# A change to a kernel

A Trainium2 kernel in raw Bass. Each change is traced through the code before it is run; then its result is given, and at the end why.

## The inputs

From the reference program:

~~~python
kernel_name = 'mk_seq_preln_d1_jaxref_r4_0dbe1c'
_drawn_inputs = setup_inputs
def setup_inputs(seed: int=0):
    np.random.seed(seed)
    _w = jnp.asarray
    def _L0_attn_setup():
        import jax, jax.numpy as jnp
        import numpy as np
        import math
        D_MODEL = 256
        NUM_HEADS = 16
        HEAD = D_MODEL // NUM_HEADS
        EPS = 1e-05
        def _layernorm(x, w, b):
            mean = jnp.mean(x, axis=-1, keepdims=True)
            var = jnp.var(x, axis=-1, keepdims=True)
            return (x - mean) * w / jnp.sqrt(var + EPS) + b
        key = jax.random.key(seed)
        ks = jax.random.split(key, 5)
        x = jax.random.normal(ks[0], (2, 512, D_MODEL), dtype=jnp.float32)
        wq = jax.random.uniform(ks[1], (NUM_HEADS, D_MODEL, HEAD), dtype=jnp.float32) * 0.02
        wk = jax.random.uniform(ks[2], (NUM_HEADS, D_MODEL, HEAD), dtype=jnp.float32) * 0.02
        wv = jax.random.uniform(ks[3], (NUM_HEADS, D_MODEL, HEAD), dtype=jnp.float32) * 0.02
        wo = jax.random.uniform(ks[4], (D_MODEL, D_MODEL), dtype=jnp.float32) * 0.02
        ln_w = jnp.ones((D_MODEL,), dtype=jnp.float32)
        ln_b = jnp.zeros((D_MODEL,), dtype=jnp.float32)
        return {'x': x, 'ln_w': ln_w, 'ln_b': ln_b, 'wq': wq, 'wk': wk, 'wv': wv, 'wo': wo}
    _L0_attn_in = _L0_attn_setup()
    def _L0_ffn_setup():
        import jax, jax.numpy as jnp
        import numpy as np
        B, T, E, C, H, G = (2, 512, 8, 256, 512, 16)
        key = jax.random.key(seed)
        ks = jax.random.split(key, 7)
        return {'hidden_states': jax.random.normal(ks[0], (B, T, C), jnp.float32), 'w_red': jax.random.normal(ks[1], (C, G), jnp.float32) * 0.02, 'wg': jax.random.normal(ks[2], (E, G), jnp.float32), 'W1': jax.random.normal(ks[3], (E, C, H), jnp.float32) * 0.02, 'b1': jax.random.normal(ks[4], (E, H), jnp.float32) * 0.02, 'W2': jax.random.normal(ks[5], (E, H, C), jnp.float32) * 0.02, 'b2': jax.random.normal(ks[6], (E, C), jnp.float32) * 0.02}
    _L0_ffn_in = _L0_ffn_setup()
    _d = {'L0_attn_x': _L0_attn_in['x'], 'L0_attn_ln_w': _L0_attn_in['ln_w'], 'L0_attn_ln_b': _L0_attn_in['ln_b'], 'L0_attn_wq': _L0_attn_in['wq'], 'L0_attn_wk': _L0_attn_in['wk'], 'L0_attn_wv': _L0_attn_in['wv'], 'L0_attn_wo': _L0_attn_in['wo'], 'L0_ffn_w_red': _L0_ffn_in['w_red'], 'L0_ffn_wg': _L0_ffn_in['wg'], 'L0_ffn_W1': _L0_ffn_in['W1'], 'L0_ffn_b1': _L0_ffn_in['b1'], 'L0_ffn_W2': _L0_ffn_in['W2'], 'L0_ffn_b2': _L0_ffn_in['b2']}
    _x0 = _d['L0_attn_x']
    _d['L0_attn_x'] = jax.random.normal(jax.random.fold_in(jax.random.key(seed), 1), (8, 1024, 256), dtype=_x0.dtype)
    del _x0
    return _d
def setup_inputs(seed=0):
    import zlib
    import numpy as np
    out = dict(_drawn_inputs(seed))
    spreads = {'L0_attn_ln_w': (1.0, 0.6), 'L0_attn_ln_b': (0.0, 0.404)}
    factors = {'L0_attn_wq': 8.0,
     'L0_attn_wk': 8.0,
     'L0_attn_wv': 8.0,
     'L0_attn_wo': 8.0,
     'L0_ffn_w_red': 7.83,
     'L0_ffn_wg': 7.818,
     'L0_ffn_W1': 7.767,
     'L0_ffn_b1': 64.0,
     'L0_ffn_W2': 7.547,
     'L0_ffn_b2': 200.0}
    for name, (base, spread) in spreads.items():
        noise = np.random.default_rng([zlib.crc32(name.encode()), seed]).standard_normal(out[name].shape)
        drawn = base * np.exp(spread * noise) if base else spread * noise
        out[name] = jnp.asarray(drawn.astype(out[name].dtype))
    for name, factor in factors.items():
        out[name] = (out[name] * factor).astype(out[name].dtype)
    return out
~~~

## The kernel

This version passes the check below. Parts that the changes do not touch are left out, as marked.

~~~python
from contextlib import ExitStack
import concourse.bass as bass
from concourse import mybir
P = 128
F32 = mybir.dt.float32
BF16 = mybir.dt.bfloat16
I32 = mybir.dt.int32
U32 = mybir.dt.uint32
ALU = mybir.AluOpType
ACT = mybir.ActivationFunctionType
X = mybir.AxisListType.X
B, S, D = 8, 1024, 256
H, HD = 16, 16
NTOK = B * S
DK = D // P
E, FF, RED = 8, 512, 16
FK = FF // P
EPS = 1e-5
CH = 512
CT = CH // P
NCH = NTOK // CH
PARTS = 3
GH = 4
GROUPS = B * H // GH
PAIRS = GROUPS // 2
# ... lines 26 to 28 left out
KROWS = 6 * HD
MROWS = KROWS + PARTS
MASK = -1e30
REGION = NTOK + P
ROWW = D + 4
TILES = NTOK // P + E
NOWHERE = NTOK + P
def lin(i, u, n, k, q=0):
    return i * (n * k) + (u * k + q)
def wait(eng, sem, value):
    if isinstance(value, int) and value <= 0:
        return
    eng.wait_ge(sem, value)
def wait_alone(eng, sem, value, passed):
    wait(eng, sem, value)
    if not isinstance(value, int):
        eng.sem_inc(passed, 1)
def build(nc, x, ln_w, ln_b, wq, wk, wv, wo, w_red, wg, W1, b1, W2, b2, out):
# ... lines 47 to 49 left out
    xz_dram = nc.dram_tensor("xz_dram", (NCH, CH, D), F32, kind="Internal").ap()
    attn_dram = nc.dram_tensor("attn_dram", (PAIRS, S, P), F32, kind="Internal").ap()
    dealt = nc.dram_tensor("dealt", (E * REGION + P, ROWW), F32, kind="Internal").ap()
    with ExitStack() as ctx:
        def sb(name, shape, dt=F32):
            return ctx.enter_context(nc.sbuf_tensor(name, shape, dt))
        def sem(name):
            return ctx.enter_context(nc.semaphore(name))
        psum = ctx.enter_context(nc.psum_tensor("psum", [P, 8, 512], F32))
        c = dict(
            ident=sb("ident", [P, P]), identb=sb("identb", [P, P], BF16),
# ... lines 61 to 75 left out
        mlp(nc, psum, c["ident"], s_weights, w1, w2, b1s, b2s, tile_row, tile_expert, dealt, out)
def projections(nc, psum, c, s_wo, x, ln_w, ln_b, wq, wk, wv, wo, w_red, wg,
                qparts, kparts, vrows, xz_dram):
    with ExitStack() as ctx:
        def sb(name, shape, dt=F32):
            return ctx.enter_context(nc.sbuf_tensor(name, shape, dt))
        def sem(name):
            return ctx.enter_context(nc.semaphore(name))
        ident, identb, mask, below, ones = c["ident"], c["identb"], c["mask"], c["below"], c["ones"]
        lnw, lnb, minus_half = c["lnw"], c["lnb"], c["minus_half"]
# ... lines 86 to 89 left out
        xz = sb("xz", [P, 2, CT, D])
# ... lines 91 to 94 left out
        stats = sb("stats", [P, CT, 6])
        mv = sb("mv", [P, 2, 2, CT, 2])
        ve = sb("ve", [P, 2, 2, CT])
# ... lines 98 to 108 left out
        var_ready, rstd_ready, ve_ready = sem("var_ready"), sem("rstd_ready"), sem("ve_ready")
        stats_ready, z_ready, yn_ready = sem("stats_ready"), sem("z_ready"), sem("yn_ready")
# ... lines 111 to 119 left out
        N2 = NCH // 2
# ... lines 121 to 125 left out
            def chunk(i, u, last=False):
                wait(sp, xz_ready, lin(i, u, 2, 1, 1))
                sp.dma_start(xz_dram[bass.ds(lin(i, u, 2, 1), 1)].rearrange("o (t p) d -> p (o t) d", p=P),
                             xz[:, u]).then_inc(xz_out[u], 16)
                if not last:
                    load_x(i + 1, u)
                for m in range(4):
                    wait(sp, part3, lin(i, u, 2, 4, m + 1))
                    dst = (qparts if m < 2 else kparts)[:, bass.ds(i + (m % 2) * B, 1), :, u * CH:(u + 1) * CH]
                    sp.dma_start(dst.rearrange("a o p n -> p (o a) n"), parts[:, u, m]).then_inc(parts_out[u], 16)
                wait(sp, v_copied, lin(i, u, 2, 2, 2))
                for half in range(2):
                    dst = vrows[bass.ds(i + half * B, 1), u * CH:(u + 1) * CH]
                    sp.dma_start(dst.rearrange("o (t p) n -> p (o t) n", p=P),
                                 vsb[:, u, :, half * 8:half * 8 + 8, :].rearrange("p t h w -> p t (h w)")
                                 ).then_inc(v_out[u], 16)
# ... lines 142 to 176 left out
            def chunk(i, u):
                for norm in range(2):
                    wait_alone(pool, var_ready, lin(i, u, 2, 2, norm + 1), passed)
                    pool.tensor_scalar(ve[:, u, norm], mv[:, u, norm, :, 1], EPS, None, ALU.add).then_inc(ve_ready, 1)
                    wait(pool, ve_ready, lin(i, u, 2, 2, norm + 1))
                    pool.tensor_tensor(rstd[:, u, norm], ve[:, u, norm], minus_half[:, :], ALU.pow).then_inc(rstd_ready, 1)
                wait(pool, xz_out[u], lin(i, 0, 1, 16))
                wait(pool, z_ready, lin(i, u, 2, 1, 1))
                pool.tensor_tensor(xz[:, u], xt[:, u], z[:, u], ALU.add).then_inc(xz_ready, 1)
# ... lines 186 to 209 left out
            dve.tensor_copy(c["wr"][:, :, :], psum[:, 2, 0:DK * E].rearrange("p (k e) -> p k e", k=DK)
                            ).then_inc(s_rc, 1)
# ... lines 212 to 309 left out
        def _(pe):
# ... lines 311 to 316 left out
            last.then_inc(s_rp, 1)
# ... lines 318 to 320 left out
            last.then_inc(s_rp, 1)
            pe.wait_ge(s_rc, 7)
            def turn(i, u):
                wait(pe, yn_ready, lin(i, u, 2, 1, 1))
                wait(pe, yT_ready, lin(i, u, 2, 1))
                for k in range(DK):
                    for t in range(CT):
                        last = pe.transpose(psum[:, 6 + k, t * P:(t + 1) * P], yn[:, u, t, k * P:(k + 1) * P],
                                            ident[:, :])
                last.then_inc(turned, 1)
            def project(i, u):
                wait(pe, yT_ready, lin(i, u, 2, 1, 1))
                for m in range(4):
                    wait(pe, rest_ready, lin(i, u, 2, 4, m - 3))
                    for k in range(DK):
                        last = pe.matmul(psum[:, m], wqkv[:, m // 2, k, (m % 2) * P:(m % 2 + 1) * P],
                                         yT[:, u, k], start=(k == 0), stop=(k == DK - 1))
                    last.then_inc(qk_ready, 1)
                for t in range(CT):
                    if t % 2 == 0:
                        wait(pe, v_copied, lin(i, u, 2, 2, t // 2 - 1))
                    for k in range(DK):
                        last = pe.matmul(psum[:, 4 + t // 2, (t % 2) * D:(t % 2 + 1) * D],
                                         yT[:, u, k, t * P:(t + 1) * P], wqkv[:, 2, k],
                                         start=(k == 0), stop=(k == DK - 1))
                    if t % 2:
                        last.then_inc(v_ready, 1)
# ... lines 348 to 351 left out
            with pe.Fori(1, N2) as i:
# ... lines 353 to 355 left out
                turn(i, 1)
            project(N2 - 1, 1)
# ... lines 358 to 373 stand in the diff
    with ExitStack() as ctx:
        def sb(name, shape, dt=F32):
            return ctx.enter_context(nc.sbuf_tensor(name, shape, dt))
        def sem(name):
            return ctx.enter_context(nc.semaphore(name))
        ident, identb, mask = c["ident"], c["identb"], c["mask"]
        qst = sb("qst", [P, GU, 2, GH, CH], BF16)
        kst = sb("kst", [P, GU, GH, S], BF16)
        vst = sb("vst", [P, 2, ST, GH * VW])
        pT = sb("pT", [P, 3, GH, CH])
# ... lines 384 to 394 left out
        filled, drained = sem("filled"), sem("drained")
        m_split, m_chain = sem("m_split"), sem("m_chain")
        st_ready, exp_done, masked, pv_done = sem("st_ready"), sem("exp_done"), sem("masked"), sem("pv_done")
# ... lines 398 to 410 stand in the diff
                group(0, g)
            with eng.Fori(1, NG - 1) as i:
                for g in range(GU):
                    group(i, g)
            for g in range(GU):
                group(NG - 1, g, last=(g == GU - 1))
        @block.sync
        def _(sp):
            def load_stack(i, g):
                i, g = i + g // GU, g % GU
                pair, h0 = lin(i, g // 2, 2, 1), (g % 2) * GH * HD
                heads = slice(h0, h0 + GH * HD)
                row = 0
                for part, times in Q_ROWS:
                    for k in range(times):
                        for half in range(2):
                            src = qparts[part, bass.ds(pair, 1), heads, half * CH:(half + 1) * CH].rearrange(
                                "o (h e) n -> e (o h) n", e=HD)
                            sp.dma_start(qst[row + k * HD:row + (k + 1) * HD, g, half], src).then_inc(stack_in[g], 16)
                        src = kparts[k, bass.ds(pair, 1), heads].rearrange("o (h e) n -> e (o h) n", e=HD)
                        sp.dma_start(kst[row + k * HD:row + (k + 1) * HD, g], src).then_inc(stack_in[g], 16)
                    row += times * HD
            def load_v(i, g):
                i, g = i + g // GU, g % GU
                src = vrows[bass.ds(lin(i, g // 2, 2, 1), 1), :, (g % 2) * GH * VW:(g % 2 + 1) * GH * VW]
                sp.dma_start(vst[:, g % 2], src.rearrange("o (t p) n -> p (o t) n", p=P)).then_inc(v_in[g % 2], 16)
            def load_max(i, g, half):
                wait(sp, m_split, lin(i, g, GU, 2, half + 1))
                for part in range(PARTS):
                    row = KROWS + part
# ... lines 441 to 447 stand in the diff
                             attn[:, buf]).then_inc(attn_out[buf], 16)
            def group(i, g, last=False):
                wait(sp, pv_done, lin(i, g, GU, NU))
                if not last:
# ... lines 452 to 459 left out
            sp.wait_ge(s_ones, 1)
# ... lines 461 to 466 left out
            for buf in range(2):
                sp.wait_ge(attn_out[buf], 16 * NG)
        @block.gpsimd
        def _(pool):
            passed = sem("pool_passed7")
            pool.memset(kst[96:MROWS], 1.0).then_inc(s_ones, 1)
            def group(i, g, last=False):
                diagonal = 0
# ... lines 475 to 481 stand in the diff
                    diagonal += 1
            over_groups(pool, group)
        @block.scalar
        def _(act):
            def evacuate(i, g, half):
# ... lines 487 to 502 stand in the diff
                          W1.rearrange("e (k p) f -> p e k f", p=P)).then_inc(s_weights, 16)
            act.dma_start(w2[:, :].rearrange("p (e k f) -> p e k f", e=E, k=FK),
# ... lines 505 to 507 left out
            act.dma_start(b2s[:, :], b2.rearrange("(o e) f -> o (e f)", o=1).broadcast_to([P, E * D])
# ... lines 509 to 512 left out
        def _(dve):
            def largest(g, k, buf, count):
                tile, h0, n = ITEMS[k]
                cols = (tile + 1) * P
                wait(dve, filled, count)
# ... lines 518 to 526 left out
                dve.tensor_reduce(dst, src, X, ALU.max, negate=True).then_inc(drained, 1)
            def split_max(i, g, half, buf, count):
                wait(dve, filled, count)
# ... lines 530 to 534 left out
                dve.tensor_tensor(mrest[:, :], turned, p1, ALU.subtract).then_inc(drained, 1)
                wait(dve, drained, count)
                dve.tensor_copy(p2, mrest[:, :]).then_inc(m_chain, 1)
                wait(dve, m_chain, lin(i, g, GU, 4, 2 * half + 2))
                dve.tensor_tensor(p3, mrest[:, :], p2, ALU.subtract).then_inc(m_split, 1)
            def normalise(i, g, half, buf, count):
                wait(dve, filled, count)
# ... lines 542 to 545 left out
                dve.reciprocal(rsum[:, half], src[:, :, :, HD]).then_inc(rsum_ready, 1)
                wait(dve, rsum_ready, lin(i, g, GU, 2, half + 2))
                dst = attn[:, (g4 // 2) % 2, half * CT:(half + 1) * CT, (g4 % 2) * GH * HD:(g4 % 2 + 1) * GH * HD]
                dve.tensor_tensor(dst.rearrange("p t (h d) -> p t h d", h=GH), src[:, :, :, 0:HD],
                                  rsum[:, half].rearrange("p t (h o) -> p t h o", o=1).broadcast_to([P, CT, GH, HD]),
                                  ALU.mult).then_inc(drained, 1)
            def drain(i, g, entry, buf, count):
                if entry in ("m0", "m1"):
                    split_max(i, g, int(entry[1]), buf, count)
                elif entry in ("o0", "o1"):
                    normalise(i, g, int(entry[1]), buf, count)
                else:
# ... lines 558 to 569 stand in the diff
            over_groups(dve, group)
            normalise(NG - 1, GU - 1, 1, END % 2, at(NG - 1, GU - 1, END - len(FIRST)))
        @block.tensor
        def _(pe):
            def first_pass(g, k, buf):
                tile, h0, n = ITEMS[k]
                b = g % GU
                cols = (tile + 1) * P
                buf = psum[:, 2 * buf:2 * buf + 2].rearrange("p b n -> p (b n)")
                for a in range(n):
                    h = h0 + a
                    at0 = a * cols if tile < 2 else a * 512
                    q = qst[0:KROWS, b, tile // CT, h, (tile % CT) * P:(tile % CT + 1) * P]
                    for t0 in range(0, cols, 512):
                        t1 = min(cols, t0 + 512)
                        pe.matmul(buf[:, at0 + t0:at0 + t1], q, kst[0:KROWS, b, h, t0:t1], start=True,
                                  stop=(t1 < cols), skip_group_check=True)
                    mm = pe.matmul(buf[:, at0 + cols - P:at0 + cols], identb[:, :], mask[:, :], start=False,
# ... lines 588 to 600 stand in the diff
                        mm = pe.transpose(psum[:, 2 * buf, t * P:(t + 1) * P], oT[:, int(entry[1]), t * P:(t + 1) * P],
                                          ident[:, :])
# ... lines 603 to 617 stand in the diff
                if n == 0:
                    wait(pe, v_in[g % 2], lin(i, g // 2, 2, 16, 16))
                if j == 0:
                    wait(pe, oT_ready, lin(i, g, GU, 2, half))
# ... lines 622 to 628 stand in the diff
                                   skip_group_check=True)
# ... lines 630 to 646 stand in the diff
            over_groups(pe, group)
            weigh(NG - 1, GU - 1, NU - 1)
            fill(NG - 1, GU - 1, "o1", END % 2, at(NG - 1, GU - 1, END - len(FIRST)))
def routing(nc, psum, c, s_wo, attn_dram, xz_dram, dealt, tile_row, tile_expert):
    with ExitStack() as ctx:
        def sb(name, shape, dt=F32):
            return ctx.enter_context(nc.sbuf_tensor(name, shape, dt))
# ... lines 654 to 663 stand in the diff
        mv = sb("mv_r", [P, 2, CT, 2])
        ve = sb("ve_r", [P, 2, CT])
# ... lines 666 to 668 left out
        expsum = sb("expsum", [P, CT])
        order = sb("order", [P, CT, E])
        first = sb("first", [P, CT, E])
# ... lines 672 to 678 stand in the diff
        slot8 = sb("slot8", [P, E], I32)
# ... lines 680 to 693 left out
        at_in = [sem(f"at_in{u}") for u in range(2)]
        xz_in = [sem(f"xz_in{u}") for u in range(2)]
        s_init = sem("s_init")
        a_turned, aT_ready, wo_ready, x1_ready = sem("a_turned"), sem("aT_ready"), sem("wo_ready"), sem("x1_ready")
        stats_ready, var_ready, rstd_ready, ve_ready = (
            sem("stats_ready2"), sem("var_ready2"), sem("rstd_ready2"), sem("ve_ready2"))
        h_ready, h_turned, hT_ready = sem("h_ready"), sem("h_turned"), sem("hT_ready")
# ... lines 701 to 727 stand in the diff
        @block.gpsimd
        def _(pool):
            passed = sem("pool_passed13")
# ... lines 731 to 745 left out
            pool.memset(nobody[:, :], 0.0).then_inc(s_init, 1)
# ... lines 747 to 837 stand in the diff
                    for before in range(t):
                        pe.matmul(psum[:, 7, t * E:(t + 1) * E], ones[:, :], chosen[:, before], start=False,
                                  stop=True, skip_group_check=True)
                for t in range(CT):
# ... lines 842 to 910 stand in the diff
                dve.tensor_scalar(token[:, :], token[:, :], float(CH), None, ALU.add)
# ... lines 912 to 928 stand in the diff
                done += 1
                ins.then_inc(step, 1)
                dve.wait_ge(step, done)
            dve.wait_ge(slot_ready, NCH)
            dve.tensor_tensor(slot8[:, :], counts[:, :], lane8[:, :], ALU.add).then_inc(s_tail, 1)
# ... lines 934 to 950 left out
def mlp(nc, psum, ident, s_weights, w1, w2, b1s, b2s, tile_row, tile_expert, dealt, out):
    with ExitStack() as ctx:
        def sb(name, shape, dt=F32):
            return ctx.enter_context(nc.sbuf_tensor(name, shape, dt))
        def sem(name):
            return ctx.enter_context(nc.semaphore(name))
        TU = 8
        NT = TILES // TU
        rows = sb("rows_m", [P, TU, ROWW])
        hn = sb("hn_m", [P, 2, D])
        hT = sb("hT_m", [P, 2, DK, P])
# ... lines 962 to 964 left out
        o1 = sb("o1", [P, 2, D])
        orow = sb("orow", [P, TU, D])
        token = sb("token_m", [P, TU, 1], I32)
        row_in = [sem(f"row_in{u}") for u in range(TU)]
        h_ready, h_turned, hT_ready = sem("h_ready3"), sem("h_turned3"), sem("hT_ready3")
# ... lines 970 to 972 left out
        sent = [sem(f"sent_m{u}") for u in range(TU)]
# ... lines 974 to 987 left out
        def _(sp):
            def tile(i, u):
                wait(sp, orow_ready, lin(i, u, TU, 1, 1 - TU))
                row = entry(sp, tile_row, i, u, E * REGION)
                sp.dma_start(rows[:, u], dealt[bass.ds(row, P), :]).then_inc(row_in[u], 16)
            over_tiles(sp, tile)
        @block.gpsimd
        def _(pool):
            passed = sem("pool_passed19")
# ... lines 997 to 1007 left out
            def normed(i, u):
                if beyond(i, u):
                    return
                n, u4 = lin(i, u, TU, 1), u % TU
                wait(dve, row_in[u4], lin(i + u // TU, 0, 1, 16, 16))
                wait(dve, h_turned, n - 1)
                dve.tensor_scalar(hn[:, u % 2], rows[:, u4, 0:D], rows[:, u4, D + 2:D + 3], rows[:, u4, D + 3:D + 4],
                                  ALU.subtract, ALU.mult).then_inc(h_ready, 1)
# ... lines 1016 to 1077 left out
            def turn_h(i, u):
                if beyond(i, u):
                    return
                n = lin(i, u, TU, 1)
                wait(pe, h_ready, n + 1)
                wait(pe, hT_ready, n - 1)
                for k in range(DK):
                    mm = pe.transpose(psum[:, u % 2, k * P:(k + 1) * P], hn[:, u % 2, k * P:(k + 1) * P], ident[:, :])
                mm.then_inc(h_turned, 1)
# ... lines 1087 to 1133 left out
~~~

## The check

Each version is built for the chip and then run in the instruction-level simulator with its race detector on. The run must end, and the outputs must be finite and agree with the reference within bounds. A version can fail by a data race, a semaphore race, a deadlock, NaN or inf, wrong values, a read of memory that it has not written, or a refusal by the build. The simulator fills memory that was never written with NaN and refuses most reads of bytes that still belong to an earlier tile.

## Change 1, to the kernel above

~~~diff
--- before.py
+++ after.py
@@ -358,16 +358,34 @@
 UNITS = [(0, j) for j in range(4)] + [(1, j) for j in range(8)]
 ITEMS = [(0, 0, 4), (1, 0, 4)] + [(i, h, 2) for i in (2, 3) for h in (0, 2)] + [
     (i, h, 1) for i in range(4, 8) for h in range(4)]
-ROTATION = [[20, 21], ["o1", "m1"], [], [], [0, 1, 2], [3, 4, 5], ["o0", 6, 7], [8, 9, 10], [11, 12, "m0"],
-            [13, 14, 15], [16, 17], [18, 19]]
-OWN = 4
-ENTRIES = sum(len(r) for r in ROTATION)
-FIRST = [0, 1, 2, 3, 4, 5, 6, "m0"] + list(range(7, 20))
-assert ENTRIES % 2 == 0
 NU = len(UNITS)
+EVACUATE = 14, 3
 SB = 3
 GU = 4
 NG = GROUPS // GU
+def columns(c, j):
+    return CH - max(0, j - 4 * c) * P
+STEPS = []
+for _n, _unit in enumerate(UNITS):
+    _heads = {4: [1] * 4, 3: [1] * 4, 2: [2, 1, 1] if _n < 4 else [2, 2], 1: [4]}[columns(*_unit) // P]
+    STEPS += [(_n, sum(_heads[:_k]), _nh) for _k, _nh in enumerate(_heads)]
+NS = len(STEPS)
+assert NS % SB == 0
+def steps_to(n):
+    return len([1 for step in STEPS if step[0] <= n])
+WEIGH = [steps_to(n) - 1 for n in range(NU)]
+ROTATION = {0: [20], 2: [21], 5: ["o1"], 7: ["m1"],
+            11: [0], 12: [1], 13: [2], 15: [3], 16: [4], 17: [5], 19: ["o0"], 20: [6], 21: ["m0"], 22: [7],
+            23: [8], 24: [9], 25: [10], 26: [11], 27: [12], 29: [13], 30: [14], 31: [15], 33: [16], 34: [17],
+            36: [18], 37: [19]}
+ORDER = [(s, e) for s in sorted(ROTATION) for e in ROTATION[s]]
+NAMES = [e for _, e in ORDER]
+ENTRIES = len(ORDER)
+OWN = NAMES.index(0)
+FIRST = [e for e in NAMES[OWN:] if e != "o0"]
+assert ENTRIES % 2 == 0
+for _m, _items in (("m0", range(6)), ("m1", range(6, 22))):
+    assert all((NAMES.index(_m) - OWN) % ENTRIES >= (NAMES.index(_k) - OWN) % ENTRIES + 2 for _k in _items)
 def columns(c, j):
     return CH - max(0, j - 4 * c) * P
 def attention(nc, psum, c, qparts, kparts, vrows, attn_dram, experts, resident, s_weights):
@@ -398,13 +416,11 @@
         oT_ready, rsum_ready = sem("oT_ready"), sem("rsum_ready")
         def at(i, g, pos):
             return lin(i, g, GU, ENTRIES, len(FIRST) + pos + 1)
-        def owner(n, entry):
+        def owner(entry):
             if entry == "o1":
                 return -1
-            return 0 if entry == "o0" or n < OWN else 1
-        END = len(FIRST) + len([e for n, r in enumerate(ROTATION) for e in r if owner(n, e) < 1])
-        def position(entry):
-            return sum(ROTATION, []).index(entry)
+            return 0 if entry == "o0" or NAMES.index(entry) < OWN else 1
+        END = len(FIRST) + len([e for e in NAMES if owner(e) < 1])
         block = ctx.enter_context(nc.Block())
         def over_groups(eng, group):
             for g in range(GU):
@@ -441,7 +457,7 @@
                     sp.dma_start(qst[row:row + 1, g % GU, half].rearrange("o h (t n) -> o (h t) n", n=P),
                                  mparts[:, half, part]).then_inc(m_in[half], 16)
             def store(i, g, count=None):
-                wait(sp, drained, at(i, g, position("o1")) if count is None else count)
+                wait(sp, drained, at(i, g, NAMES.index("o1")) if count is None else count)
                 pair = lin(i, g // 2, 2, 1, -1)
                 buf = (g // 2 + 1) % 2
                 sp.dma_start(attn_dram[bass.ds(pair, 1)].rearrange("o (t p) n -> p (o t) n", p=P),
@@ -475,7 +491,7 @@
                 for n, (half, j) in enumerate(UNITS):
                     if j < 4 * half:
                         continue
-                    wait_alone(pool, exp_done, lin(i, g, GU, NU * GH, (n + 1) * GH), passed)
+                    wait_alone(pool, exp_done, lin(i, g, GU, NS, steps_to(n)), passed)
                     part = pT[:, n % 3, :, 0:P]
                     pool.affine_select(out=part, in_=part, compare_op=ALU.is_ge, fill=0.0, base=0,
                                        pattern=[[0, GH], [1, P]], channel_multiplier=-1).then_inc(masked, 1)
@@ -487,16 +503,17 @@
                 wait(act, pv_done, lin(i, g, GU, NU, 4 + 8 * half))
                 act.activation(oT[:, half], psum[:, 7], ACT.Copy).then_inc(oT_ready, 1)
             def group(i, g, last=False):
-                for n, (half, j) in enumerate(UNITS):
-                    cols = columns(half, j)
-                    wait(act, pv_done, lin(i, g, GU, NU, n - 2))
-                    for h in range(GH):
-                        wait(act, st_ready, lin(i, g, GU, NU * GH, n * GH + h + 1))
-                        act.activation(pT[:, n % 3, h, 0:cols], psum[:, 4 + (n * GH + h) % SB, 0:cols], ACT.Exp,
-                                       scale=HD ** -0.5).then_inc(exp_done, 1)
-                    if n == 0 and not (isinstance(i, int) and i * GU + g == 0):
+                for s, (n, h0, nh) in enumerate(STEPS):
+                    cols = columns(*UNITS[n])
+                    if h0 == 0:
+                        wait(act, pv_done, lin(i, g, GU, NU, n - 2))
+                    wait(act, st_ready, lin(i, g, GU, NS, s + 1))
+                    act.activation(pT[:, n % 3, h0:h0 + nh, 0:cols],
+                                   psum[:, 4 + s % SB, 0:nh * cols].rearrange("p (h n) -> p h n", h=nh), ACT.Exp,
+                                   scale=HD ** -0.5).then_inc(exp_done, 1)
+                    if s == EVACUATE[1] and not (isinstance(i, int) and i * GU + g == 0):
                         evacuate(i, g - 1, 1)
-                    if n == 4:
+                    if s == EVACUATE[0]:
                         evacuate(i, g, 0)
             (W1, b1, W2, b2), (w1, b1s, w2, b2s) = experts, resident
             act.dma_start(w1[:, :].rearrange("p (e k f) -> p e k f", e=E, k=DK),
@@ -558,12 +575,10 @@
                     largest(g, entry, buf, count)
             def group(i, g, last=False):
                 pos = 0
-                for n in range(NU):
-                    for entry in ROTATION[n]:
-                        ahead = owner(n, entry)
-                        if not (last and ahead > 0):
-                            drain(i, g + ahead, entry, (len(FIRST) + pos) % 2, at(i, g, pos))
-                            pos += 1
+                for entry in NAMES:
+                    if not (last and owner(entry) > 0):
+                        drain(i, g + owner(entry), entry, (len(FIRST) + pos) % 2, at(i, g, pos))
+                        pos += 1
             dve.memset(oT[:, 1], 1.0).then_inc(s_oT, 1)
             for pos, entry in enumerate(FIRST):
                 drain(0, 0, entry, pos % 2, pos + 1)
@@ -588,13 +603,12 @@
                                    stop=True, skip_group_check=True)
                 return mm
             def fill(i, g, entry, buf, count):
-                small = entry in ("m0", "m1")
                 if entry == 0:
                     wait(pe, stack_in[g % GU], lin(i + g // GU, 0, 1, 18 * 16, 18 * 16))
                 if entry in ("o0", "o1"):
                     wait(pe, oT_ready, lin(i, g, GU, 2, int(entry[1]) + 1))
                 wait(pe, drained, count - 2)
-                if small:
+                if entry in ("m0", "m1"):
                     mm = pe.transpose(psum[0:GH * CT, 2 * buf, 0:P], mneg[:, g % 2, int(entry[1])], ident[:, :])
                 elif entry in ("o0", "o1"):
                     for t in range(CT):
@@ -603,15 +617,18 @@
                 else:
                     mm = first_pass(g, entry, buf)
                 mm.then_inc(filled, 1)
-            def scores(i, g, n, h):
+            def scores(i, g, s):
+                n, h0, nh = STEPS[s]
                 half, j = UNITS[n]
                 cols = columns(half, j)
-                if j == 0 and h == 0:
+                if j == 0 and h0 == 0:
                     wait(pe, m_in[half], lin(i, g, GU, 16 * PARTS, 16 * PARTS))
-                wait(pe, exp_done, lin(i, g, GU, NU * GH, n * GH + h + 1 - SB))
-                pe.matmul(psum[:, 4 + (n * GH + h) % SB, 0:cols], kst[0:MROWS, g, h, j * P:(j + 1) * P],
-                          qst[0:MROWS, g, half, h, CH - cols:CH],
-                          start=True, stop=True).then_inc(st_ready, 1)
+                wait(pe, exp_done, lin(i, g, GU, NS, s + 1 - SB))
+                for a in range(nh):
+                    mm = pe.matmul(psum[:, 4 + s % SB, a * cols:(a + 1) * cols],
+                                   kst[0:MROWS, g, h0 + a, j * P:(j + 1) * P],
+                                   qst[0:MROWS, g, half, h0 + a, CH - cols:CH], start=True, stop=True)
+                mm.then_inc(st_ready, 1)
             def weigh(i, g, n):
                 half, j = UNITS[n]
                 cols = columns(half, j)
@@ -622,7 +639,7 @@
                 if j >= 4 * half:
                     wait(pe, masked, lin(i, g, GU, 8, j + 1))
                 else:
-                    wait(pe, exp_done, lin(i, g, GU, NU * GH, (n + 1) * GH))
+                    wait(pe, exp_done, lin(i, g, GU, NS, steps_to(n)))
                 for h in range(GH):
                     mm = pe.matmul(psum[32 * h:32 * h + 32, 7, CH - cols:CH], vst[:, g % 2, j, h * VW:(h + 1) * VW],
                                    pT[:, n % 3, h, 0:cols], start=(j == 0), stop=(j == 4 * half + 3),
@@ -630,17 +647,18 @@
                 mm.then_inc(pv_done, 1)
             def group(i, g, last=False):
                 pos = 0
-                for n in range(NU):
-                    left = [e for e in ROTATION[n] if not (last and owner(n, e) > 0)]
-                    for h in range(GH):
-                        scores(i, g, n, h)
-                        if h < len(left):
-                            fill(i, g + owner(n, left[h]), left[h], (len(FIRST) + pos) % 2, at(i, g, pos))
+                for s in range(NS):
+                    scores(i, g, s)
+                    for entry in ROTATION.get(s, []):
+                        if not (last and owner(entry) > 0):
+                            fill(i, g + owner(entry), entry, (len(FIRST) + pos) % 2, at(i, g, pos))
                             pos += 1
-                    if n > 0:
-                        weigh(i, g, n - 1)
-                    elif not (isinstance(i, int) and i * GU + g == 0):
-                        weigh(i, g - 1, NU - 1)
+                    if s in WEIGH:
+                        n = WEIGH.index(s)
+                        if n > 0:
+                            weigh(i, g, n - 1)
+                        elif not (isinstance(i, int) and i * GU + g == 0):
+                            weigh(i, g - 1, NU - 1)
             pe.wait_ge(s_oT, 1)
             for pos, entry in enumerate(FIRST):
                 fill(0, 0, entry, pos % 2, pos + 1)
@@ -654,10 +672,11 @@
         def sem(name):
             return ctx.enter_context(nc.semaphore(name))
         ident, below, ones, counts = c["ident"], c["below"], c["ones"], c["counts"]
+        RU = 4
         at = sb("at", [P, 2, 2, CT, P])
         xz = sb("xz_r", [P, 2, CT, D])
         aT = sb("aT", [P, 2, DK, CH])
-        rows = sb("rows", [P, 2, CT, ROWW])
+        rows = sb("rows", [P, RU, CT, ROWW])
         hn = sb("hn", [P, 2, CT, D])
         hT = sb("hT", [P, 2, DK, CH])
         stats = sb("stats_r", [P, CT, 6])
@@ -672,7 +691,7 @@
         best = sb("best", [P, CT])
         chosen = sb("chosen", [P, CT, E], BF16)
         place = sb("place", [P, CT, E])
-        slot = sb("slot", [P, 2, CT], I32)
+        slot = sb("slot", [P, RU, CT], I32)
         token = sb("token", [P, CT])
         nobody = sb("nobody", [P, ROWW])
         lane8 = sb("lane8", [P, E])
@@ -701,27 +720,37 @@
         logits_ready, shifted_ready, exp_ready = sem("logits_ready"), sem("shifted_ready"), sem("exp_ready")
         chosen_ready, rank_ready, slot_ready = sem("chosen_ready"), sem("rank_ready"), sem("slot_ready")
         step = sem("step")
-        sent = [sem(f"sent{u}") for u in range(2)]
+        sent = [sem(f"sent{u}") for u in range(RU)]
         s_tail, s_nobody, s_pad = sem("s_tail"), sem("s_nobody"), sem("s_pad")
         block = ctx.enter_context(nc.Block())
-        N2 = NCH // 2
+        NR = NCH // RU
+        def over_rounds(eng, one):
+            for u in range(RU):
+                one(0, u)
+            with eng.Fori(1, NR) as i:
+                for u in range(RU):
+                    one(i, u)
+            for u in range(2):
+                one(NR, u)
+        def absent(i, u):
+            return isinstance(i, int) and not 0 <= i * RU + u < NCH
         @block.sync
         def _(sp):
             def load(i, u):
+                n, part = lin(i, u // 2, RU // 2, 1), u % 2
                 for half in range(2):
-                    sp.dma_start(at[:, u, half], attn_dram[bass.ds(i + half * B, 1), u * CH:(u + 1) * CH].rearrange(
-                        "o (t p) n -> p (o t) n", p=P)).then_inc(at_in[u], 16)
-                sp.dma_start(xz[:, u], xz_dram[bass.ds(lin(i, u, 2, 1), 1)].rearrange("o (t p) d -> p (o t) d", p=P)
-                             ).then_inc(xz_in[u], 16)
+                    sp.dma_start(at[:, part, half], attn_dram[bass.ds(n + half * B, 1), part * CH:(part + 1) * CH
+                                                              ].rearrange("o (t p) n -> p (o t) n", p=P)
+                                 ).then_inc(at_in[part], 16)
+                sp.dma_start(xz[:, part], xz_dram[bass.ds(lin(i, u, RU, 1), 1)].rearrange("o (t p) d -> p (o t) d", p=P)
+                             ).then_inc(xz_in[part], 16)
             def chunk(i, u):
-                wait(sp, a_turned, lin(i, u, 2, 1, -1))
-                wait(sp, x1_ready, lin(i, u, 2, 1, -1))
+                if absent(i, u):
+                    return
+                wait(sp, a_turned, lin(i, u, RU, 1, -1))
+                wait(sp, x1_ready, lin(i, u, RU, 1, -1))
                 load(i, u)
-            for u in range(2):
-                chunk(0, u)
-            with sp.Fori(1, N2) as i:
-                for u in range(2):
-                    chunk(i, u)
+            over_rounds(sp, chunk)
             sp.wait_ge(s_init, 10)
             sp.dma_start(dealt[E * REGION:E * REGION + P, :], nobody[:, :]).then_inc(s_nobody, 16)
             sp.wait_ge(s_nobody, 16)
@@ -747,91 +776,107 @@
             pool.wait_ge(s_init, 9)
             pool.memset(nobody[:, D + 1:D + 2], float(NOWHERE)).then_inc(s_init, 1)
             def deviation(i, u):
-                wait_alone(pool, var_ready, lin(i, u, 2, 1, 1), passed)
-                pool.tensor_scalar(ve[:, u], mv[:, u, :, 1], EPS, None, ALU.add).then_inc(ve_ready, 1)
-                wait(pool, ve_ready, lin(i, u, 2, 1, 1))
-                pool.tensor_tensor(rows[:, u, :, D + 3], ve[:, u], c["minus_half"][:, :], ALU.pow).then_inc(rstd_ready, 1)
+                if absent(i, u):
+                    return
+                wait_alone(pool, var_ready, lin(i, u, RU, 1, 1), passed)
+                pool.tensor_scalar(ve[:, u % 2], mv[:, u % 2, :, 1], EPS, None, ALU.add).then_inc(ve_ready, 1)
+                wait(pool, ve_ready, lin(i, u, RU, 1, 1))
+                pool.tensor_tensor(rows[:, u % RU, :, D + 3], ve[:, u % 2], c["minus_half"][:, :], ALU.pow
+                                   ).then_inc(rstd_ready, 1)
             def deal(i, u):
-                wait_alone(pool, slot_ready, lin(i, u, 2, 1, 1), passed)
+                if absent(i, u):
+                    return
+                wait_alone(pool, slot_ready, lin(i, u, RU, 1, 1), passed)
                 for t in range(CT):
                     pool.indirect_dma_start(
-                        out=dealt[:, :], out_offset=bass.IndirectOffsetOnAxis(ap=slot[:, u, t:t + 1].bitcast(U32), axis=0),
-                        in_=rows[:, u, t], in_offset=None).then_inc(sent[u], 16)
-            deviation(0, 0)
-            deviation(0, 1)
-            deal(0, 0)
-            with pool.Fori(1, N2) as i:
-                deviation(i, 0)
-                deal(i - 1, 1)
-                deviation(i, 1)
-                deal(i, 0)
-            deal(N2 - 1, 1)
+                        out=dealt[:, :],
+                        out_offset=bass.IndirectOffsetOnAxis(ap=slot[:, u % RU, t:t + 1].bitcast(U32), axis=0),
+                        in_=rows[:, u % RU, t], in_offset=None).then_inc(sent[u % RU], 16)
+            def one(i, u):
+                deviation(i, u)
+                deal(i, u - 2)
+            over_rounds(pool, one)
             pool.wait_ge(s_tail, 1)
             for e in range(E):
                 pool.indirect_dma_start(
                     out=dealt[:, :], out_offset=bass.IndirectOffsetOnAxis(ap=slot8[:, e:e + 1].bitcast(U32), axis=0),
                     in_=nobody[:, :], in_offset=None).then_inc(s_pad, 16)
-            for u in range(2):
-                pool.wait_ge(sent[u], 16 * CT * N2)
+            for u in range(RU):
+                pool.wait_ge(sent[u], 16 * CT * NR)
             pool.wait_ge(s_pad, 16 * E)
         @block.scalar
         def _(act):
             def turn_attention(i, u):
-                wait(act, a_turned, lin(i, u, 2, 1, 1))
-                act.activation(aT[:, u], psum[:, 0:2], ACT.Copy).then_inc(aT_ready, 1)
+                if absent(i, u):
+                    return
+                wait(act, a_turned, lin(i, u, RU, 1, 1))
+                wait(act, wo_ready, lin(i, u, RU, 1, -1))
+                act.activation(aT[:, u % 2], psum[:, 0:2], ACT.Copy).then_inc(aT_ready, 1)
             def turn_h(i, u):
-                wait(act, h_turned, lin(i, u, 2, 1, 1))
-                act.activation(hT[:, u], psum[:, 4:6], ACT.Copy).then_inc(hT_ready, 1)
+                if absent(i, u):
+                    return
+                wait(act, h_turned, lin(i, u, RU, 1, 1))
+                wait(act, logits_ready, lin(i, u, RU, 1, -1))
+                act.activation(hT[:, u % 2], psum[:, 4:6], ACT.Copy).then_inc(hT_ready, 1)
             def gate(i, u):
-                wait(act, shifted_ready, lin(i, u, 2, 1, 1))
+                if absent(i, u):
+                    return
+                wait(act, shifted_ready, lin(i, u, RU, 1, 1))
                 act.activation(exps[:, :, :], shifted[:, :, :], ACT.Exp).then_inc(exp_ready, 1)
+            def one(i, u):
+                gate(i, u - 2)
+                turn_h(i, u - 1)
+                turn_attention(i, u + 1)
             turn_attention(0, 0)
-            turn_attention(0, 1)
-            turn_h(0, 0)
-            gate(0, 0)
-            with act.Fori(1, N2) as i:
-                turn_attention(i, 0)
-                turn_h(i - 1, 1)
-                gate(i - 1, 1)
-                turn_attention(i, 1)
-                turn_h(i, 0)
-                gate(i, 0)
-            turn_h(N2 - 1, 1)
-            gate(N2 - 1, 1)
+            over_rounds(act, one)
         @block.tensor
         def _(pe):
             pe.wait_ge(s_wo, 16)
-            def attended(i, u):
-                wait(pe, at_in[u], lin(i, 0, 1, 32, 32))
-                wait(pe, aT_ready, lin(i, u, 2, 1))
+            def turn_attention(i, u):
+                if absent(i, u):
+                    return
+                wait(pe, at_in[u % 2], lin(i, u // 2, RU // 2, 32, 32))
+                wait(pe, aT_ready, lin(i, u, RU, 1))
                 for k in range(DK):
                     for t in range(CT):
-                        mm = pe.transpose(psum[:, k, t * P:(t + 1) * P], at[:, u, k, t], ident[:, :])
+                        mm = pe.transpose(psum[:, k, t * P:(t + 1) * P], at[:, u % 2, k, t], ident[:, :])
                 mm.then_inc(a_turned, 1)
-                wait(pe, aT_ready, lin(i, u, 2, 1, 1))
-                wait(pe, x1_ready, lin(i, u, 2, 1))
+            def times_wo(i, u):
+                if absent(i, u):
+                    return
+                wait(pe, aT_ready, lin(i, u, RU, 1, 1))
+                wait(pe, x1_ready, lin(i, u, RU, 1))
                 for t in range(CT):
                     for k in range(DK):
-                        mm = pe.matmul(psum[:, 2 + t // 2, (t % 2) * D:(t % 2 + 1) * D], aT[:, u, k, t * P:(t + 1) * P],
-                                       c["wo"][:, k], start=(k == 0), stop=(k == DK - 1))
+                        mm = pe.matmul(psum[:, 2 + t // 2, (t % 2) * D:(t % 2 + 1) * D],
+                                       aT[:, u % 2, k, t * P:(t + 1) * P], c["wo"][:, k],
+                                       start=(k == 0), stop=(k == DK - 1))
                 mm.then_inc(wo_ready, 1)
-            def router(i, u):
-                wait(pe, h_ready, lin(i, u, 2, 1, 1))
-                wait(pe, hT_ready, lin(i, u, 2, 1))
+            def turn_h(i, u):
+                if absent(i, u):
+                    return
+                wait(pe, h_ready, lin(i, u, RU, 1, 1))
+                wait(pe, hT_ready, lin(i, u, RU, 1))
                 for k in range(DK):
                     for t in range(CT):
-                        mm = pe.transpose(psum[:, 4 + k, t * P:(t + 1) * P], hn[:, u, t, k * P:(k + 1) * P], ident[:, :])
+                        mm = pe.transpose(psum[:, 4 + k, t * P:(t + 1) * P], hn[:, u % 2, t, k * P:(k + 1) * P],
+                                          ident[:, :])
                 mm.then_inc(h_turned, 1)
-                wait(pe, hT_ready, lin(i, u, 2, 1, 1))
-                wait(pe, shifted_ready, lin(i, u, 2, 1))
+            def logits(i, u):
+                if absent(i, u):
+                    return
+                wait(pe, hT_ready, lin(i, u, RU, 1, 1))
+                wait(pe, shifted_ready, lin(i, u, RU, 1))
                 for t in range(CT):
                     for k in range(DK):
-                        mm = pe.matmul(psum[:, 6, t * E:(t + 1) * E], hT[:, u, k, t * P:(t + 1) * P], c["wr"][:, k],
+                        mm = pe.matmul(psum[:, 6, t * E:(t + 1) * E], hT[:, u % 2, k, t * P:(t + 1) * P], c["wr"][:, k],
                                        start=(k == 0), stop=(k == DK - 1))
                 mm.then_inc(logits_ready, 1)
             def rank(i, u):
-                wait(pe, chosen_ready, lin(i, u, 2, 1, 1))
-                wait(pe, slot_ready, lin(i, u, 2, 1))
+                if absent(i, u):
+                    return
+                wait(pe, chosen_ready, lin(i, u, RU, 1, 1))
+                wait(pe, slot_ready, lin(i, u, RU, 1))
                 flat = chosen[:, :, :].rearrange("p t e -> p (t e)")
                 pe.matmul(psum[:, 7, 0:CT * E], below[:, :], flat, start=True, stop=False, skip_group_check=True)
                 for t in range(1, CT):
@@ -842,69 +887,77 @@
                     mm = pe.matmul(psum[:, 7, CT * E:CT * E + E], ones[:, :], chosen[:, t], start=False,
                                    stop=(t == CT - 1), skip_group_check=True)
                 mm.then_inc(rank_ready, 1)
-            attended(0, 0)
-            attended(0, 1)
-            router(0, 0)
-            rank(0, 0)
-            with pe.Fori(1, N2) as i:
-                attended(i, 0)
-                router(i - 1, 1)
-                rank(i - 1, 1)
-                attended(i, 1)
-                router(i, 0)
-                rank(i, 0)
-            router(N2 - 1, 1)
-            rank(N2 - 1, 1)
+            def one(i, u):
+                times_wo(i, u)
+                rank(i, u - 2)
+                turn_h(i, u - 1)
+                turn_attention(i, u + 1)
+                logits(i, u - 1)
+            turn_attention(0, 0)
+            over_rounds(pe, one)
         @block.vector
         def _(dve):
             passed = sem("dve_passed16")
             dve.wait_ge(s_init, 10)
             def normed(i, u):
-                wait(dve, wo_ready, lin(i, u, 2, 1, 1))
-                wait(dve, xz_in[u], lin(i, 0, 1, 16, 16))
-                wait(dve, sent[u], lin(i, 0, 1, 16 * CT))
-                dve.tensor_tensor(rows[:, u, :, 0:D], psum[:, 2:4].rearrange("p b (t d) -> p (b t) d", d=D), xz[:, u],
+                if absent(i, u):
+                    return
+                own = rows[:, u % RU]
+                wait(dve, wo_ready, lin(i, u, RU, 1, 1))
+                wait(dve, xz_in[u % 2], lin(i, u // 2, RU // 2, 16, 16))
+                wait(dve, sent[u % RU], lin(i, 0, 1, 16 * CT))
+                dve.tensor_tensor(own[:, :, 0:D], psum[:, 2:4].rearrange("p b (t d) -> p (b t) d", d=D), xz[:, u % 2],
                                   ALU.add).then_inc(x1_ready, 1)
-                wait(dve, x1_ready, lin(i, u, 2, 1, 1))
+                wait(dve, x1_ready, lin(i, u, RU, 1, 1))
                 for t in range(CT):
-                    last = dve.bn_stats(stats[:, t], rows[:, u, t, 0:D])
+                    last = dve.bn_stats(stats[:, t], own[:, t, 0:D])
                 last.then_inc(stats_ready, 1)
-                wait_alone(dve, stats_ready, lin(i, u, 2, 1, 1), passed)
+                wait_alone(dve, stats_ready, lin(i, u, RU, 1, 1), passed)
                 for t in range(CT):
-                    last = dve.bn_aggr(mv[:, u, t], stats[:, t])
+                    last = dve.bn_aggr(mv[:, u % 2, t], stats[:, t])
                 last.then_inc(var_ready, 1)
-                wait(dve, var_ready, lin(i, u, 2, 1, 1))
-                dve.tensor_copy(rows[:, u, :, D + 2], mv[:, u, :, 0])
-                wait(dve, rstd_ready, lin(i, u, 2, 1, 1))
+                wait(dve, var_ready, lin(i, u, RU, 1, 1))
+                dve.tensor_copy(own[:, :, D + 2], mv[:, u % 2, :, 0])
+                wait(dve, rstd_ready, lin(i, u, RU, 1, 1))
+                wait(dve, h_turned, lin(i, u, RU, 1, -1))
                 for t in range(CT):
-                    last = dve.tensor_scalar(hn[:, u, t], rows[:, u, t, 0:D], mv[:, u, t, 0:1],
-                                             rows[:, u, t, D + 3:D + 4], ALU.subtract, ALU.mult)
+                    last = dve.tensor_scalar(hn[:, u % 2, t], own[:, t, 0:D], mv[:, u % 2, t, 0:1],
+                                             own[:, t, D + 3:D + 4], ALU.subtract, ALU.mult)
                 last.then_inc(h_ready, 1)
-            STEPS = 7
-            def choose(i, u):
-                n = 0
+            BEFORE, STEPS = 3, 7
+            def stepwise(i, u, n):
                 def then(ins):
                     nonlocal n
                     n += 1
                     ins.then_inc(step, 1)
-                    wait(dve, step, lin(i, u, 2, STEPS, n))
+                    wait(dve, step, lin(i, u, RU, STEPS, n))
+                return then
+            def choose(i, u):
+                if absent(i, u):
+                    return
+                then = stepwise(i, u, 0)
                 logits = psum[:, 6, 0:CT * E].rearrange("p (t e) -> p t e", e=E)
                 def wide(a):
                     return a.rearrange("p (t o) -> p t o", o=1).broadcast_to([P, CT, E])
-                wait(dve, logits_ready, lin(i, u, 2, 1, 1))
+                wait(dve, logits_ready, lin(i, u, RU, 1, 1))
                 then(dve.tensor_reduce(lmax[:, :], logits, X, ALU.max))
                 dve.tensor_tensor(shifted[:, :, :], logits, wide(lmax[:, :]), ALU.subtract).then_inc(shifted_ready, 1)
-                wait(dve, shifted_ready, lin(i, u, 2, 1, 1))
+                wait(dve, shifted_ready, lin(i, u, RU, 1, 1))
                 then(dve.scalar_tensor_tensor(out=first[:, :, :], in0=shifted[:, :, :], scalar=0.0, in1=order[:, :, :],
                                               op0=ALU.is_equal, op1=ALU.mult))
                 then(dve.tensor_reduce(best[:, :], first[:, :, :], X, ALU.max))
                 dve.tensor_tensor(chosen[:, :, :], first[:, :, :], wide(best[:, :]), ALU.is_equal
                                   ).then_inc(chosen_ready, 1)
-                wait(dve, exp_ready, lin(i, u, 2, 1, 1))
+            def deal_out(i, u):
+                if absent(i, u):
+                    return
+                then = stepwise(i, u, BEFORE)
+                own = rows[:, u % RU]
+                wait(dve, exp_ready, lin(i, u, RU, 1, 1))
                 then(dve.tensor_reduce(expsum[:, :], exps[:, :, :], X, ALU.add))
-                dve.reciprocal(rows[:, u, :, D], expsum[:, :])
-                dve.tensor_copy(rows[:, u, :, D + 1], token[:, :])
-                wait(dve, rank_ready, lin(i, u, 2, 1, 1))
+                dve.reciprocal(own[:, :, D], expsum[:, :])
+                dve.tensor_copy(own[:, :, D + 1], token[:, :])
+                wait(dve, rank_ready, lin(i, u, RU, 1, 1))
                 then(dve.tensor_tensor(place[:, :, :], psum[:, 7, 0:CT * E].rearrange("p (t e) -> p t e", e=E),
                                        counts[:, :].rearrange("p (o e) -> p o e", o=1).broadcast_to([P, CT, E]),
                                        ALU.add))
@@ -912,17 +965,12 @@
                 then(dve.tensor_tensor(first[:, :, :], place[:, :, :], chosen[:, :, :], ALU.mult))
                 dve.tensor_tensor(counts[:, :], psum[:, 7, CT * E:CT * E + E], counts[:, :], ALU.add)
                 then(dve.tensor_reduce(best[:, :], first[:, :, :], X, ALU.add))
-                dve.tensor_copy(slot[:, u], best[:, :]).then_inc(slot_ready, 1)
-                assert n == STEPS
-            normed(0, 0)
-            normed(0, 1)
-            choose(0, 0)
-            with dve.Fori(1, N2) as i:
-                normed(i, 0)
-                choose(i - 1, 1)
-                normed(i, 1)
-                choose(i, 0)
-            choose(N2 - 1, 1)
+                dve.tensor_copy(slot[:, u % RU], best[:, :]).then_inc(slot_ready, 1)
+            def one(i, u):
+                choose(i, u - 2)
+                normed(i, u)
+                deal_out(i, u - 2)
+            over_rounds(dve, one)
             done = STEPS * NCH
             def then(ins):
                 nonlocal done
~~~

### Trace

1. Hunks in order.
 - Module constants: `STEPS`, `NS`, `WEIGH`, a dict `ROTATION`, `NAMES`, `OWN`, `FIRST`, two asserts.
 - `owner`, `END`, and the `drained` wait in `store`.
 - Pool's `exp_done` wait.
 - ACT `group`: one exp per step, banks 4 to 6, `pT`, evacuations after steps 14 and 3.
 - DVE `group`: walks `NAMES`.
 - PE `fill`, `scores`, `weigh`, `group`: `st_ready`, `exp_done`, `filled`.
 - Routing: `rows`, `slot`, `sent` grow to `RU = 4`; `over_rounds` and `absent` are new, and every engine's loop is rebuilt on them. Banks 0 to 7 are in use; `at_in`, `a_turned`, `aT_ready` and `wo_ready` are recounted.

2. Constants. Widths of units 0 to 11 are 512, 384, 256, 128, then 512 five times, 384, 256, 128. Steps per unit are 4, 4, 3, 1, then 4 five times, 4, 2, 1, so NS = 39, divisible by 3. `WEIGH` = 3, 7, 10, 11, 15, 19, 23, 27, 31, 35, 37, 38. `NAMES` = 20, 21, o1, m1, 0 to 5, o0, 6, m0, 7 to 19: 26 entries, even. OWN = 4. `FIRST` has 21 entries with m0 at place 7. END = 21 + 5 = 26.
 Asserts: m0 sits 8 after OWN and item 5 sits 5 after, so 8 >= 7. m1 sits at 25 and item 21 at 23, so 25 >= 25. Both hold.

3. Can m0 be transposed before its maxima are written? `wait(pe, drained, count - 2)` for m0 at pos 12 covers positions up to 10, and item 5 is at 9. In `FIRST`, m0 has count 8 and waits for 6, which is items 0 to 5. For m1 at pos 3 it covers pos 1, item 21. Covered.

4. Several heads in one bank. The largest `nh * cols` is 4·128 or 2·256 = 512 fp32, one bank. Each matmul has `start=True, stop=True`. The Trainium skill's PSUM page says the first-matmul flag clears bits over the bank, not data, and nothing accumulates here, so earlier heads' columns survive. Matmuls complete in program order, so `mm.then_inc(st_ready, 1)` on the last head covers all. Reuse of the bank is held by `wait(pe, exp_done, lin(i, g, GU, NS, s + 1 - SB))`. The exp operands match as [P, nh, cols].

5. Does `pT[:, n % 3]` stay safe? ACT waits `pv_done >= n - 2` at `h0 == 0`, meaning unit n-3 is weighed. Pool waits `steps_to(n)`, and weighing waits for `masked`, or for `steps_to(n)` where the unit is unmasked. Yes.

6. Cycles in attention. Unit 3 starts at step 11 and needs `pv_done` 1, incremented at step 7. Unit 6 at step 20 needs 4, from step 15. Unit 10 at step 36 needs 8, from step 31. Unit 11 at step 38 needs 9, from step 35. Evacuation of half 0 follows exp 14 and needs `pv_done` 4, whose `weigh(3)` is at step 15; `scores(15)` needs only 13 exps. Entry o0 at step 19 finds that evacuation done. Half 1 of g-1 leaves after exp 3, with `weigh(g - 1, 11)` at step 3, and o1 fills at step 5. `m1` fills at step 7, ahead of half 1's scores at step 12. No cycle in the printed lines; the middle of sync's `group` is left out.

7. Routing, first trips. NCH = 16, so NR = 4; `over_rounds` issues (0, 0..3), a loop i = 1..3, then (4, 0) and (4, 1). PE turns chunk 0, then `one(0, 0)` does `times_wo(0)` and `turn_attention(0, 1)`. ACT copies chunk 0, then chunk 1 after `a_turned` 2. `one(0, 1)` does `times_wo(1)` after `x1_ready` 1, `turn_h(0)`, `turn_attention(2)`, `logits(0)`. Sync's chunk 2 needs `a_turned` 1 and `x1_ready` 1. At `one(0, 2)` DVE runs `choose(0)`, `normed(2)`, `deal_out(0)`, while PE runs `times_wo(2)` and then `rank(0)`. These move forward.

8. Reuse in routing. `rows[:, u % RU]` is rewritten after `sent[u % RU]` reaches 64·i, and Pool's column D + 3 follows through `var_ready`. `shifted` of chunk n+1 is written after `deal_out(n)` has waited for `exp_ready`, and `chosen` after `rank_ready`. `aT` is guarded by `wo_ready` n-1, `hT` by `logits_ready` n-1. The step count is 3 in `choose` plus 4 in `deal_out`, matching STEPS = 7. `rows` grows by 8320 bytes per partition in a phase with the attention tiles released, so space is not a concern.

9. Last loop trip: does a lookahead run past chunk 15? `one` on PE calls `turn_attention(i, u + 1)`. Its guard is `return isinstance(i, int) and not 0 <= i * RU + u < NCH`. Inside `with eng.Fori(1, NR) as i`, i is a runtime value: `wait_alone` and the attention code both branch on integer against other. So `absent` is False for every call traced in the loop. The end is exclusive, as the old peeled `N2 - 1` calls and final `sent` totals required. At i = 3, u = 3 the call is `turn_attention(3, 4)`, chunk 16, which does not exist.

10. What that call waits for: `wait(pe, at_in[u % 2], lin(i, u // 2, RU // 2, 32, 32))` with u = 4 is `at_in[0] >= 3·64 + 2·32 + 32 = 288`. Sync issues chunks 0 to 15 in the same rounds, and its (4, 0) and (4, 1) are integers and absent. Even chunks number 8, at two DMAs of 16 each: `at_in[0]` ends at 256. Check on a real call: chunk 14 (i = 3, u = 2) waits for 192 + 32 + 32 = 256, which is met. So 288 is one chunk too many and no other line increments `at_in[0]`.

11. Consequences. PE stops there before `logits(14)`. ACT's matching `turn_attention(3, 4)` waits for `a_turned` 17, which never comes. DVE's `choose` of chunk 14 waits for `logits_ready` 15. Pool's `deal` of 14 waits for `slot_ready`. Every engine but sync's early part stalls. The other lookaheads (`u - 1`, `u - 2`) stay in range for i >= 1, and the peeled rounds are caught by `absent`.

12. Weighing. The attention rewrite closes on its printed waits, and no earlier race or illegal operand was found. The loop's final trip asks for a seventeenth chunk on every schedule, so the run is expected to hang in routing.

Verdict before the run: it deadlocks (chance of passing: 4 in 100).

### Result

The version deadlocked.

~~~text
DeadlockException: Deadlock detected!
simulate(): machine quiescent with 17 timeline(s) still parked — deadlock:
  core 0 I-8619: parked on SemWait { wait: SyncWait { sync_type: semaphore, id: 180, ant_name: Some("slot_ready"), wait_mode: sem_ge_imm, wait_value: Some(15), wait_reg: None }, receive_overhead_ns: 8 }
  core 0 I-8750: parked on SemWait { wait: SyncWait { sync_type: semaphore, id: 164, ant_name: Some("a_turned"), wait_mode: sem_ge_reg, wait_value: None, wait_reg: Some("Activation_tmp_8747") }, receive_overhead_ns: 4 }
  core 0 I-9155: parked on SemWait { wait: SyncWait { sync_type: semaphore, id: 159, ant_name: Some("at_in0"), wait_mode: sem_ge_reg, wait_value: None, wait_reg: Some("PE_tmp_9152") }, receive_overhead_ns: 12 }
  core 0 I-9633: parked on SemWait { wait: SyncWait { sync_type: semaphore, id: 175, ant_name: Some("logits_ready"), wait_mode: sem_ge_imm, wait_value: Some(15), wait_reg: None }, receive_overhead_ns: 7 }
[cut]
~~~

## Trying a fix

Steps 9 to 11 found it: PE's register wait on `at_in0` and ACT's on `a_turned` match `turn_attention(3, 4)`; the immediate 15s on `logits_ready` and `slot_ready` are chunk 14's. The list is cut. Peeling the last round lets `absent` see integers on both engines.

~~~diff
--- before.py
+++ after.py
@@ -728,9 +728,9 @@
             for u in range(RU):
                 one(0, u)
-            with eng.Fori(1, NR) as i:
+            with eng.Fori(1, NR - 1) as i:
                 for u in range(RU):
                     one(i, u)
-            for u in range(2):
-                one(NR, u)
+            for u in range(RU + 2):
+                one(NR - 1, u)
         def absent(i, u):
             return isinstance(i, int) and not 0 <= i * RU + u < NCH
~~~

The loop now ends with i = 2, whose furthest lookahead is chunk 12. The peeled calls carry integers 12 to 17, so chunk 16 is dropped on PE and ACT, while the lookbacks still finish chunks 14 and 15. Each chunk keeps its count, and `sent` still ends at 256. The extra unrolled round adds instructions. A race that the hang hid in the new overlap remains the main risk; the recounted waits show none. Chance of passing: 80 in 100.

The patched version passed the check.

The run confirms that issuing the last round with an integer i removes the hang and that no second fault shows in the simulator; the patched version was not run on a chip. The patch cures the fault: no engine asks for chunk 16 any more, and no wait is loosened. The lookahead, the four-deep `rows` and the attention rewrite all stay. It gives up one loop trip to unrolled code.

## Why change 1 failed

The rule that decides the case comes from the code: a wait for a count above the total of the increments that the program issues can never pass. A guard on Python integers cannot drop a call traced with a runtime i, since that one call serves all trips of the loop.

The earlier kernel's routing needed no guard. Its loop called `attended(i, 0)` and `attended(i, 1)` for i below N2, so it never reached past the last chunk.

A chip would hang too (not run); the Trainium skill's page on debugging hangs lists unsatisfiable semaphore waits as a cause.

The trace in hindsight. The verdict was right. Steps 9 and 10 decided it: the guard is blind to a runtime i, and the count waited for exceeds the total issued. Step 11's chain agrees with the parked waits.

Step 9 inferred the exclusive end of `Fori` from the old peeled calls and the final totals; the patched version's `NR - 1` agrees. Step 6 rested partly on left-out lines of sync's `group`. The patched version keeps the attention rewrite and passes, which settles that doubt for the simulator only.

To carry over. When a software pipeline gains a lookahead such as `u + 1`, evaluate it on the last runtime trip and check whether its out-of-range guard acts on a runtime index, comparing the count waited for with the total increments issued.
